# A change to a kernel

A Trainium2 kernel in raw Bass. Each change is traced through the code before it is run; then its result is given, and at the end why.

## The inputs

From the reference program:

~~~python
kernel_name = 'mk_gnn_resnorm_d4_gnn_r8_a47b42'
~~~

The reference program's inputs, by name, type and shape:

~~~text
x: float32 [6250, 96]
src: int32 [106250]
dst: int32 [106250]
edge_attr_17: float32 [106250, 17]
edge_attr_32: float32 [106250, 32]
L0_gnn_W1_msg: float32 [96, 96]
L0_gnn_W1_edge: float32 [32, 96]
L0_gnn_W1_root: float32 [96, 96]
L0_gnn_b1: float32 [96]
L0_gnn_W2_msg: float32 [96, 96]
L0_gnn_W2_edge: float32 [32, 96]
L0_gnn_W2_root: float32 [96, 96]
L0_gnn_b2: float32 [96]
L1_gnn_W1: float32 [96, 17]
L1_gnn_b1: float32 [96]
L1_gnn_W2: float32 [96, 96]
L1_gnn_b2: float32 [96]
L1_gnn_Ws: float32 [96, 96]
L1_gnn_bs: float32 [96]
L1_gnn_Wn: float32 [96, 96]
L1_gnn_bn: float32 [96]
L3_gnn_weight: float32 [96, 96]
L3_gnn_bias: float32 [96]
~~~

## The kernel

This version passes the check below. Parts that the changes do not touch are left out, as marked.

~~~python
from contextlib import ExitStack
import concourse.bass as bass
from concourse import mybir
F32 = mybir.dt.float32
BF16 = mybir.dt.bfloat16
I32 = mybir.dt.int32
ALU = mybir.AluOpType
ACT = mybir.ActivationFunctionType
AX = mybir.AxisListType
N, E, D = 6250, 106250, 96
DE32 = 32
COPIES = (0, 64, 96)
PART_AT = (0, 64, 96)
P = 128
QT = 4
Q = QT * P
CT = 4 * QT
CHUNK = CT * P
PAIRS = -(-E // (2 * CHUNK))
EP = PAIRS * 2 * CHUNK
TILES = EP // P
QUARTERS = 8 * PAIRS
GT = 5
GROUPS = 10
GPAIRS = GROUPS // 2
NT = GT * GROUPS
NP = NT * P
GN = GT * P
# ... lines 29 to 34 stand in the diff
PASSES = 6
EDGE32, EDGE17, PLAIN = "edge32", "edge17", "plain"
# ... lines 37 to 49 stand in the diff
    out_v = out.rearrange("(t p) f -> p t f", p=P)
    bn_dim = nc.vector.BN_STATS_DIM
    ctx = ExitStack()
    with ctx:
        def sb(name, shape, dt=F32):
            return ctx.enter_context(nc.sbuf_tensor(name, shape, dt))
        def sem(name):
            return ctx.enter_context(nc.semaphore(name))
        src_ix = sb("src_ix", [P, 2, CT], I32)
        gath = sb("gath", [P, 2, CT, D])
        ea = sb("ea", [P, 2, CHUNK])
# ... lines 61 to 64 left out
        msg = sb("msg", [P, 2, QT * D])
        hid = sb("hid", [D + 1, 2, Q])
        scan = sb("scan", [D, 2, CHUNK])
        back = sb("back", [P, 2, CT * D])
        hot_lo = sb("hot_lo", [P, 2, QT, P], BF16)
        hot_hi = sb("hot_hi", [P, 2, QT, NT], BF16)
        x_sb = sb("x_sb", [P, NT, D])
        r_sb = sb("r_sb", [P, NT, D])
# ... lines 73 to 83 left out
        end_ix = sb("end_ix", [P, 2, GT], I32)
        ends = sb("ends", [P, NT], I32)
        ids = sb("ids", [P, 2, TILES], I32)
        part = sb("part", [P, TILES], I32)
        lo = {k: sb(f"lo_{k}", [P, TILES], BF16) for k in ("dst", "src")}
        hi = {k: sb(f"hi_{k}", [P, TILES], BF16) for k in ("dst", "src")}
        flag = sb("flag", [P, TILES])
        keep_s = sb("keep_s", [P, TILES], BF16)
        keep_m = sb("keep_m", [P, TILES], BF16)
        deg = sb("deg", [P, NT])
        below = sb("below", [P, NT])
        tile_sum = sb("tile_sum", [P, NT])
        has = sb("has", [P, NT])
        norms = sb("norms", [P, 2, NT])
        roots = sb("roots", [P, 2, NT])
        dis, inn = norms[:, 0, :], norms[:, 1, :]
        dis2 = sb("dis2", [P, NT])
        outn = sb("outn", [P, NT])
        ident = sb("ident", [P, P])
        upper = sb("upper", [P, P])
        ones = sb("ones", [P, P])
# ... lines 105 to 110 stand in the diff
                 ("msg2", w_l0_msg2), ("root2", w_l0_root2), ("edge2", w_l0_edge2),
                 ("edge_in_b", b_edge_in), ("edge_out", w_edge_out),
                 ("self", w_self), ("neigh", w_neigh), ("l3", w_l3)]
        for name, ap in loads:
            W[name] = sb(f"w_{name}", list(ap.shape))
        banks = ctx.enter_context(nc.psum_tensor("banks", [P, 8, 512], F32))
        back_ps = [banks[:, b, 0:QT * D] for b in (0, 1)]
        w_ps = [banks[:, b, 0:QT * D] for b in (2, 3)]
        turn_ps = [banks[0:D, b, :] for b in (4, 5)]
# ... lines 120 to 128 stand in the diff
        s_seq = sem("s_seq")
        s_const = sem("s_const")
        s_split = sem("s_split")
        s_keep_made = sem("s_keep_made")
        s_keep_out = sem("s_keep_out")
        s_x = sem("s_x")
        s_ix = [sem(f"s_ix{b}") for b in (0, 1)]
        s_ea = [sem(f"s_ea{b}") for b in (0, 1)]
# ... lines 137 to 143 left out
        s_w_parts = sem("s_w_parts")
        s_w = sem("s_w")
        s_msg = sem("s_msg")
        s_turn = sem("s_turn")
        s_scan = sem("s_scan")
        s_back = sem("s_back")
# ... lines 150 to 176 stand in the diff
                pair(i, False, False)
            pair(PAIRS - 1, False, True)
        def over_groups(eng, *stages):
            def step(i, b, known):
                for stage, lag in stages:
                    g = 2 * i + b - lag if known else None
                    if not known or 0 <= g < GROUPS:
# ... lines 184 to 186 left out
            with eng.Fori(2, GPAIRS) as i:
                step(i, 0, False)
                step(i, 1, False)
            for s in range(GROUPS, GROUPS + max(lag for _, lag in stages)):
# ... lines 191 to 193 left out
        def of_group(table, i, b):
            return table[:, bass.ds((2 * i + b) * GT, GT), :]
        def spread(table, i, b):
            return table[:, bass.ds((2 * i + b) * GT, GT)].unsqueeze(2).to_broadcast([P, GT, D])
        block = ctx.enter_context(nc.Block())
        @block.sync
        def _(sp):
            for name, ap in loads:
                sp.dma_start(W[name][:, :], ap).then_inc(s_weights if name in FIRST_USED else s_more_weights, 16)
            def load_x_t(i, b, first):
                if not first:
                    sp.wait_ge(s_mm[0], 2 * i + b - 1)
                sp.dma_start(node_t[0:D, b, :], x_t[:, bass.ds((2 * i + b) * GN, GN)]).then_inc(s_nt_in[b], 16)
            def store_y(n, table):
                def group(i, b, first):
                    sp.wait_ge(s_y[n], 2 * i + b + 1)
                    sp.dma_start(of_group(table, i, b), y[:, b, :, :]).then_inc(s_table[n][b], 16)
                return group
# ... lines 212 to 217 stand in the diff
            sp.wait_ge(s_keep_out, 32)
            for p in range(PASSES):
                edge_src = {EDGE32: ea32_t, EDGE17: ea17_t}.get(KIND[p])
                keep_d = keep_max_d if IS_MAX[p] else keep_sum_d
                def loads_of_pair(i, first, last):
                    for b in (0, 1):
                        q = 8 * i + 4 * b
# ... lines 225 to 231 stand in the diff
                                if KIND[p] == EDGE17:
                                    sp.wait_ge(s_hid_ps, q - 4)
# ... lines 234 to 243 stand in the diff
                if p == 0:
                    over_groups(sp, (store_y(n, tables_v[1]), 0))
                elif p == 1:
                    def store_node(i, b, first):
                        sp.wait_ge(s_node[n], 2 * i + b + 1)
                        sp.dma_start(of_group(tables_v[2], i, b), node[:, b, :, :]).then_inc(s_table[n][b], 16)
                    over_groups(sp, (store_node, 0))
                elif p < 5:
                    def store_r(i, b, first):
                        sp.wait_ge(s_y[n], 2 * i + b + 1)
                        sp.dma_start(of_group(tables_v[p + 1], i, b), of_group(r_sb, i, b)).then_inc(s_table[n][b], 16)
                    over_groups(sp, (store_r, 0))
                else:
                    over_groups(sp, (store_y(n, out_v), 0))
            for b in (0, 1):
                sp.wait_ge(s_table[PASSES][b], 16 * GPAIRS)
        @block.gpsimd
        def _(pool):
            pool.memset(ident[:, :], 1.0)
            pool.memset(upper[:, :], 1.0)
            pool.memset(ones[:, :], 1.0)
            pool.memset(zero_row[:, :], 0.0)
            pool.iota(iota_i[:, :], [[1, P]], base=0, channel_multiplier=0).then_inc(s_const, 1)
            pool.drain()
            pool.tensor_copy(iota_b[:, :], iota_i[:, :]).then_inc(s_const, 1)
            pool.affine_select(out=ident[:, :], in_=ident[:, :], compare_op=ALU.is_equal, fill=0.0, base=0,
# ... lines 270 to 275 stand in the diff
                def gather_pair(i, first, last):
                    for b in (0, 1):
                        pool.wait_ge(s_ix[b], 16 * (PAIRS * p + i + 1))
                        for k in range(4):
                            if not first:
                                q = QUARTERS * p + 8 * i + 4 * b + k - 7
                                pool.wait_ge(s_turn if KIND[p] == PLAIN else s_msg, q)
                            pool.sem_inc(s_passed, 1)
                            for t in range(QT * k, QT * k + QT):
                                pool.indirect_dma_start(
                                    gath[:, b, t, :], None, tables[p][:, :],
                                    bass.IndirectOffsetOnAxis(ap=src_ix[:, b, t:t + 1], axis=0),
# ... lines 288 to 294 left out
                def gather_ends(i, b, first):
                    if not first:
                        pool.wait_ge({2: s_nturn, 5: s_node}.get(p, s_agg_used)[n], 2 * i + b - 1)
                    pool.tensor_copy(end_ix[:, b, :], ends[:, bass.ds((2 * i + b) * GT, GT)]).then_inc(s_end_ix[n], 1)
                    pool.wait_ge(s_end_ix[n], 2 * i + b + 1)
                    pool.sem_inc(s_passed, 1)
                    for t in range(GT):
                        pool.indirect_dma_start(
                            agg[:, b, t, :], None, rows[:, :],
                            bass.IndirectOffsetOnAxis(ap=end_ix[:, b, t:t + 1], axis=0),
                        ).then_inc(s_agg[n][b], 16)
                over_groups(pool, (gather_ends, 0))
        @block.tensor
        def _(pe):
            pe.wait_ge(s_const, 5)
            pe.wait_ge(s_weights, 16 * len(FIRST_USED))
            def products(done, b, weights):
                for to, w in zip((y_ps[b], r_ps[b]), weights):
# ... lines 313 to 315 left out
                    for t in range(GT):
                        m = pe.matmul(to[:, t * D:(t + 1) * D], node_t[0:k, b, t * P:(t + 1) * P], W[w][:, :],
                                      start=True, stop=True)
                m.then_inc(done, 1)
            def project_x(i, b, first):
                pe.wait_ge(s_nt_in[b], 16 * (i + 1))
                if not first:
                    pe.wait_ge(s_y[0], 2 * i + b - 1)
                products(s_mm[0], b, ("msg1", None))
            def root_x(i, b, first):
                pe.wait_ge(s_nt_in[b], 16 * (i + 1 + GPAIRS))
# ... lines 327 to 334 stand in the diff
                if p < 3:
                    pe.wait_ge(s_copied[p], GROUPS)
                def hidden(i, k):
                    b, at = k // 4, k % 4 * Q
                    if at == 0:
# ... lines 340 to 342 left out
                    for n in range(3):
                        m = pe.matmul(hid_ps[k % 2], w_parts[n][:, :], parts[:, b, at:at + Q],
                                      start=n == 0, stop=n == 2)
                    m.then_inc(s_hid_ps, 1)
                def edge_rows(i, k):
                    b, at = k // 4, k % 4 * Q
                    if not under(i, k, 2):
                        pe.wait_ge(s_msg, base + 8 * i + k - 1)
                    if KIND[p] == EDGE17:
                        pe.wait_ge(s_hid, 8 * i + k + 1)
                    elif at == 0:
                        pe.wait_ge(s_ea[b], 16 * (PAIRS * p + i + 1))
                    for t in range(QT):
                        if KIND[p] == EDGE17:
                            lhs, w = hid[:, k % 2, t * P:(t + 1) * P], W["edge_out"]
                        else:
                            lhs, w = ea[0:DE32, b, at + t * P:at + (t + 1) * P], W["edge1" if p == 0 else "edge2"]
                        m = pe.matmul(w_ps[k % 2][:, t * D:(t + 1) * D], lhs, w[:, :], start=True, stop=True)
                    m.then_inc(s_w, 1)
                def turn(i, k):
                    if KIND[p] == PLAIN:
                        pe.wait_ge(s_gath[k], 16 * QT * (PAIRS * p + i + 1))
# ... lines 365 to 389 left out
                def count(i, k, first, last):
# ... lines 391 to 393 left out
                    pe.wait_ge(s_hot, hist_base + 8 * i + k - 1)
# ... lines 395 to 420 left out
                if p == 0:
                    pe.wait_ge(s_deg, 1)
                    pe.matmul(pre_ps[:, 0:NT], upper[:, :], deg[:, :], start=True, stop=True)
                    pe.matmul(pre_ps[:, NT:2 * NT], ones[:, :], deg[:, :], start=True, stop=True).then_inc(s_prefix, 1)
                    pe.wait_ge(s_ends, 1)
                def turn_nodes(i, b, first):
                    if p == 2:
                        pe.wait_ge(s_agg[n][b], 16 * GT * (i + 1))
                    else:
                        pe.wait_ge(s_node[n], 2 * i + b + 1)
                    if not (first and b == 0):
                        pe.wait_ge(s_nt[n], 2 * i + b)
                    for t in range(GT):
                        m = pe.transpose(node_turn_ps[:, t * P:(t + 1) * P],
                                         agg[:, b, t, :] if p == 2 else node[:, b, t, :], ident[:, :])
                    m.then_inc(s_nturn[n], 1)
                weights = {0: ("msg2", "root2"), 1: (None, "self"), 2: ("neigh", None), 5: ("l3", None)}.get(p)
                def multiply(i, b, first):
                    pe.wait_ge(s_nt[n], 2 * i + b + 1)
                    if not first:
                        pe.wait_ge(s_copied[n], 2 * i + b - 1)
                    products(s_mm[n], b, weights)
# ... lines 443 to 445 left out
        def _(act):
            act.dma_start(part[:, :], dst_now).then_inc(s_seq, 16)
            act.dma_start(flag[:, :].bitcast(I32), dst_before).then_inc(s_seq, 16)
            act.dma_start(ids[:, 0, :], dst_t).then_inc(s_ids, 16)
            act.dma_start(ids[:, 1, :], src_t).then_inc(s_ids, 16)
            def leave_x(i, b, first):
                if not first:
                    act.wait_ge(s_table[0][b], 16 * i)
                act.wait_ge(s_mm[0], 2 * i + b + 1)
                act.activation(y[:, b, :, :], y_ps[b].rearrange("p (t f) -> p t f", f=D), ACT.Copy).then_inc(s_y[0], 1)
            def load_x_t_again(i, b, first):
                act.wait_ge(s_mm[0], GROUPS + 2 * i + b - 1)
                act.dma_start(node_t[0:D, b, :], x_t[:, bass.ds((2 * i + b) * GN, GN)]).then_inc(s_nt_in[b], 16)
            def leave_root(i, b, first):
                act.wait_ge(s_mm[0], GROUPS + 2 * i + b + 1)
                act.activation(of_group(r_sb, i, b), r_ps[b].rearrange("p (t f) -> p t f", f=D), ACT.Copy)\
                   .then_inc(s_copied[0], 1)
# ... lines 463 to 468 stand in the diff
                base = QUARTERS * p
                def hidden_relu(i, k):
                    act.wait_ge(s_hid_ps, 8 * i + k + 1)
                    if not under(i, k, 2):
                        act.wait_ge(s_w, base + 8 * i + k - 1)
                    act.activation(hid[0:D, k % 2, :], hid_ps[k % 2], ACT.Relu, bias=W["edge_in_b"][:, 0:1])\
                       .then_inc(s_hid, 1)
                def evacuate(i, k, first):
# ... lines 477 to 484 left out
                    act.activation(back[:, b, g * QT * D:(g + 1) * QT * D], back_ps[g8 % 2], ACT.Copy).then_inc(s_evac, 1)
                    if g == 3:
                        act.wait_ge(s_evac, base + 8 * i + k - LAG + 1)
                        act.dma_start(rows_v[:, bass.ds(2 * turn_i + b, 1), :].rearrange("p c x -> p (c x)"),
                                      back[:, b, :]).then_inc(s_rows[b], 16)
                def take_part(i, b, n):
                    rows_in = slice(PART_AT[n], P)
                    if n == 0:
                        act.wait_ge(s_ea[b], 16 * (2 * PAIRS + len(COPIES) * (i + 1)))
# ... lines 494 to 497 left out
                    act.activation(parts[rows_in, b, :], ea[rows_in, b, :], ACT.Copy).then_inc(s_part[n], 1)
# ... lines 499 to 522 left out
                def take_turned(i, b, first):
                    act.wait_ge(s_nturn[n], 2 * i + b + 1)
                    if not first:
                        act.wait_ge(s_mm[n], 2 * i + b - 1)
                    act.activation(node_t[0:D, b, :], node_turn_ps, ACT.Copy).then_inc(s_nt[n], 1)
                def leave(i, b, first):
                    if p == 1:
                        act.activation(of_group(x_sb, i, b), node[:, b, :, :], ACT.Copy)
                    act.wait_ge(s_mm[n], 2 * i + b + 1)
                    if p == 0:
                        if not first:
                            act.wait_ge(s_table[n][b], 16 * i)
                        act.activation(y[:, b, :, :], y_ps[b].rearrange("p (t f) -> p t f", f=D), ACT.Copy)\
                           .then_inc(s_y[n], 1)
                    act.activation(of_group(r_sb, i, b), r_ps[b].rearrange("p (t f) -> p t f", f=D), ACT.Copy)\
                       .then_inc(s_copied[n], 1)
                def deviation(i, b, first):
                    act.wait_ge(s_var[n], 2 * i + b + 1)
                    act.activation(dev[:, b, :], mean_var[:, b, :, 1], ACT.Sqrt, bias=eps[:, 0:1]).then_inc(s_dev[n], 1)
# ... lines 542 to 546 left out
                if stages:
                    over_groups(act, *stages)
        @block.vector
        def _(ve):
            ve.memset(eps[:, :], EPS)
            ve.memset(w_in[DE32:COPIES[1], :], 0.0)
# ... lines 553 to 558 stand in the diff
            ve.tensor_scalar(flag[:, :], flag[:, :], 2.0, -1.0, ALU.mult, ALU.add)
# ... lines 560 to 572 stand in the diff
                ve.tensor_copy(w_parts[n][:, :], w_in[:, :])
                ve.drain()
                if n < 2:
                    ve.tensor_tensor(w_in[:, :], w_in[:, :], w_parts[n][:, :], ALU.subtract)
            ve.memset(parts[DE32:COPIES[1], :, :], 0.0)
            ve.memset(ea[DE32:COPIES[1], :, :], 0.0).then_inc(s_w_parts, 1)
            ve.wait_ge(s_const, 5)
            ve.drain()
            for p in range(PASSES):
                base = QUARTERS * p
                keep_op, take_op = (ALU.min, ALU.max) if IS_MAX[p] else (ALU.mult, ALU.add)
                def message(i, k):
                    ve.wait_ge(s_w, base + 8 * i + k + 1)
                    ve.wait_ge(s_gath[k], 16 * QT * (PAIRS * p + i + 1))
                    if not under(i, k, 2):
                        ve.wait_ge(s_turn, base + 8 * i + k - 1)
                    ve.tensor_tensor(msg[:, k % 2, :], w_ps[k % 2],
                                     gath[:, k // 4, QT * (k % 4):QT * (k % 4) + QT, :].rearrange("p t f -> p (t f)"),
                                     ALU.add if KIND[p] == EDGE32 else ALU.mult).then_inc(s_msg, 1)
                def leave_rest(i, b, n):
                    rows_in = slice(PART_AT[n + 1], P)
                    ve.wait_ge(s_part[n], 2 * i + b + 1)
                    ve.tensor_tensor(ea[rows_in, b, :], ea[rows_in, b, :], parts[rows_in, b, :], ALU.subtract)\
                      .then_inc(s_rest[n], 1)
                def scan_quarter(i, k, first):
                    b, at = k // 4, k % 4 * Q
                    if at == 0:
# ... lines 600 to 604 left out
                    else:
                        ve.wait_ge(s_scan, base + 8 * i + k)
                        start = scan[:, b, at - 1:at] if at else scan[:, 1 - b, CHUNK - 1:CHUNK]
                    ve.wait_ge(s_turn, base + 8 * i + k + 1)
                    ve.tensor_tensor_scan(scan[:, b, at:at + Q], keep[:, b, at:at + Q], turn_ps[k % 2],
                                          start, keep_op, take_op).then_inc(s_scan, 1)
                hist_base = QUARTERS * (p // 3)
                def one_hots(i, k, first):
                    if p not in HISTOGRAM:
                        return
                    side = HISTOGRAM[p]
# ... lines 616 to 627 stand in the diff
                    leave_rest(0, 1, 0)
                if KIND[p] != PLAIN:
                    message(0, 0)
                def pair(i, first, last):
                    for k in range(8):
                        if KIND[p] != PLAIN and not (last and k == 7):
# ... lines 634 to 636 left out
                        if KIND[p] == EDGE17 and k in SPLIT_AT and not (last and k > 1):
# ... lines 638 to 640 left out
                over_pairs(ve, pair)
                if p == 0:
                    ve.wait_ge(s_hist, QUARTERS)
                    ve.tensor_copy(deg[:, :], hist_ps).then_inc(s_deg, 1)
                    ve.drain()
                    ve.tensor_scalar(norms[:, 0, :], deg[:, :], 1.0, None, ALU.add)
# ... lines 647 to 660 stand in the diff
                    ve.wait_ge(s_roots, 1)
                    ve.reciprocal(norms[:, :, :], roots[:, :, :])
                    ve.drain()
                    ve.tensor_tensor(dis2[:, :], dis, dis, ALU.mult)
                elif p == 3:
                    ve.wait_ge(s_hist, 2 * QUARTERS)
                    ve.tensor_scalar(outn[:, :], hist_ps, 1.0, None, ALU.max).then_inc(s_deg, 1)
                    ve.wait_ge(s_roots, 2)
                    ve.reciprocal(outn[:, :], roots[:, 0, :])
                    ve.drain()
# ... lines 671 to 673 left out
                if p < 3:
                    ve.wait_ge(s_copied[p], GROUPS)
                def statistics(b):
                    ve.drain()
                    for t in range(GT):
                        ve.bn_stats(moments[:, t, :], v[:, b, t, :])
                    ve.drain()
                    for t in range(GT):
                        last = ve.bn_aggr(mean_var[:, b, t, :], moments[:, t, :])
                    last.then_inc(s_var[n], 1)
                def add_and_rectify(i, b, first):
                    ve.drain()
                    ve.wait_ge(s_agg[n][b], 16 * GT * (i + 1))
                    ve.tensor_tensor(v[:, b, :, :], agg[:, b, :, :], of_group(r_sb, i, b), ALU.add)\
                      .then_inc(s_agg_used[n], 1)
                    ve.drain()
                    if p == 0:
                        if not first:
                            ve.wait_ge(s_nturn[n], 2 * i + b - 1)
                        ve.scalar_tensor_tensor(node[:, b, :, :], v[:, b, :, :], SLOPE, v[:, b, :, :],
                                                ALU.mult, ALU.max).then_inc(s_node[n], 1)
                    else:
                        ve.scalar_tensor_tensor(sq[:, :, :], v[:, b, :, :], SLOPE, v[:, b, :, :], ALU.mult, ALU.max)
                        ve.drain()
                        ve.tensor_tensor(v[:, b, :, :], sq[:, :, :], of_group(x_sb, i, b), ALU.add)
                        statistics(b)
                def dense_sum(i, b, first):
                    products_in = y_ps[b].rearrange("p (t f) -> p t f", f=D)
                    ve.drain()
                    ve.wait_ge(s_mm[n], 2 * i + b + 1)
                    if p == 2:
                        ve.tensor_tensor(v[:, b, :, :], products_in, of_group(r_sb, i, b), ALU.add)\
                          .then_inc(s_copied[n], 1)
                        ve.drain()
                        ve.scalar_tensor_tensor(v[:, b, :, :], v[:, b, :, :], 0.0, of_group(x_sb, i, b), ALU.max, ALU.add)
                    else:
                        ve.tensor_tensor(v[:, b, :, :], products_in, of_group(x_sb, i, b), ALU.add)\
                          .then_inc(s_copied[n], 1)
                    statistics(b)
                def hop(i, b, first):
                    ve.drain()
                    ve.wait_ge(s_agg[n][b], 16 * GT * (i + 1))
                    ve.tensor_tensor(v[:, b, :, :], agg[:, b, :, :], of_group(r_sb, i, b), ALU.add)\
                      .then_inc(s_agg_used[n], 1)
                    ve.drain()
                    if p == 3:
                        ve.tensor_tensor(of_group(r_sb, i, b), v[:, b, :, :], spread(dis2, i, b), ALU.mult)\
                          .then_inc(s_y[n], 1)
                    else:
                        ve.tensor_tensor(v[:, b, :, :], v[:, b, :, :], spread(dis, i, b), ALU.mult)
                        ve.drain()
                        ve.tensor_tensor(v[:, b, :, :], v[:, b, :, :], of_group(x_sb, i, b), ALU.add)
                        statistics(b)
                def scale_in(i, b, first):
                    ve.wait_ge(s_agg[n][b], 16 * GT * (i + 1))
                    if not first:
                        ve.wait_ge(s_nturn[n], 2 * i + b - 1)
                    ve.tensor_tensor(node[:, b, :, :], agg[:, b, :, :], spread(inn, i, b), ALU.mult)\
                      .then_inc(s_node[n], 1)
                def normalise(i, b, first):
                    ve.drain()
                    ve.wait_ge(s_dev[n], 2 * i + b + 1)
                    ve.reciprocal(rstd[:, :], dev[:, b, :])
                    ve.drain()
# ... lines 738 to 742 left out
                    if p == 1:
                        if not first:
                            ve.wait_ge(s_nturn[n], 2 * i + b - 1)
                            ve.wait_ge(s_copied[n], 2 * i + b - 1)
                            ve.wait_ge(s_table[n][b], 16 * i)
                        scaled(lambda t: node[:, b, t, :]).then_inc(s_node[n], 1)
                    elif p == 5:
                        if not first:
                            ve.wait_ge(s_table[n][b], 16 * i)
                        scaled(lambda t: y[:, b, t, :]).then_inc(s_y[n], 1)
                    else:
                        scaled(lambda t: x_sb[:, bass.ds((2 * i + b) * GT + t, 1), :].rearrange("p a f -> p (a f)"))
                        ve.drain()
                        ve.tensor_tensor(of_group(r_sb, i, b), of_group(x_sb, i, b),
                                         spread(dis if p == 2 else outn, i, b), ALU.mult).then_inc(s_y[n], 1)
# ... lines 758 to 763 left out
def kernel(x, src, dst, edge_attr_17, edge_attr_32, L0_gnn_W1_msg, L0_gnn_W1_edge, L0_gnn_W1_root, L0_gnn_b1,
           L0_gnn_W2_msg, L0_gnn_W2_edge, L0_gnn_W2_root, L0_gnn_b2, L1_gnn_W1, L1_gnn_b1, L1_gnn_W2, L1_gnn_b2,
           L1_gnn_Ws, L1_gnn_bs, L1_gnn_Wn, L1_gnn_bn, L3_gnn_weight, L3_gnn_bias):
    import numpy as np
    import concourse.bacc as bacc
    from concourse.bass_utils import run_bass_kernel_spmd
    def padded(a, size, fill=0):
# ... lines 771 to 783 stand in the diff
        "w_edge_out": np.vstack([np.asarray(L1_gnn_W2).T, L1_gnn_b2]),
        "w_self": np.vstack([np.asarray(L1_gnn_Ws).T, L1_gnn_bs]),
        "w_neigh": np.vstack([np.asarray(L1_gnn_Wn).T, L1_gnn_bn]),
        "w_l3": np.vstack([L3_gnn_weight, L3_gnn_bias]),
    }
    nc = bacc.Bacc("TRN2", target_bir_lowering=False, num_devices=1)
    arrays, args = {}, {}
    for name, a in inputs.items():
        a = np.ascontiguousarray(a)
        arrays[f"in_{name}"] = a
        args[name] = nc.dram_tensor(f"in_{name}", a.shape, mybir.dt.from_np(a.dtype), kind="ExternalInput").ap()
    args["out"] = nc.dram_tensor("out_x", (NP, D), F32, kind="ExternalOutput").ap()
    gnn_kernel(nc, **args)
    result = run_bass_kernel_spmd(nc, [arrays], core_ids=[0])
    return result.results[0]["out_x"][:N]
~~~

## The check

Each version is built for the chip and then run in the instruction-level simulator with its race detector on. The run must end, and the outputs must be finite and agree with the reference within bounds. A version can fail by a data race, a semaphore race, a deadlock, NaN or inf, wrong values, a read of memory that it has not written, or a refusal by the build. The simulator fills memory that was never written with NaN and refuses most reads of bytes that still belong to an earlier tile.

## Change 1, to the kernel above

~~~diff
--- before.py
+++ after.py
@@ -29,6 +29,8 @@
 GF = GT * D
 SPLIT_AT = {3: (1, 0, 0), 4: (1, 0, 1), 5: (1, 0, 2), 7: (1, 1, 0), 0: (0, 1, 1), 1: (0, 1, 2)}
 LAG = 5
+ROW = 2 * DE32 + 2
+SRC_AT, DST_AT = 2 * DE32, 2 * DE32 + 1
 BIG = 3.3895313892515355e38
 EPS = 1e-5
 SLOPE = 0.01
@@ -37,13 +39,19 @@
 KIND = [EDGE32, EDGE32, EDGE17, PLAIN, PLAIN, PLAIN]
 IS_MAX = [True, True, False, False, False, False]
 HISTOGRAM = {0: "dst", 3: "src"}
-def gnn_kernel(nc, x_nodes, x_t, src_t, dst_t, dst_now, dst_before, ea17_t, ea32_t,
+def gnn_kernel(nc, x_nodes, x_t, src_t, dst_t, dst_now, dst_before, ea17_t, ea32_t, ea17_rows, ea32_rows,
                w_l0_msg1, w_l0_root1, w_l0_edge1, w_l0_msg2, w_l0_root2, w_l0_edge2,
                w_edge_in, b_edge_in, w_edge_out, w_self, w_neigh, w_l3, out):
     tables = [nc.dram_tensor(f"table{p}", [NP, D], F32).ap() for p in range(PASSES)]
     rows = nc.dram_tensor("scanned_rows", [EP + 1, D], F32).ap()
     keep_sum_d = nc.dram_tensor("keep_sum_d", [1, EP], BF16).ap()
     keep_max_d = nc.dram_tensor("keep_max_d", [1, EP], BF16).ap()
+    ordered = nc.dram_tensor("ordered", [EP, ROW], F32).ap()
+    ordered_ea = {EDGE32: nc.dram_tensor("ordered_ea32_t", [DE32, EP], F32).ap(),
+                  EDGE17: nc.dram_tensor("ordered_ea17_t", [DE32, EP], F32).ap()}
+    ordered_src = nc.dram_tensor("ordered_src_t", [P, TILES], I32).ap()
+    ordered_dst = nc.dram_tensor("ordered_dst", [1 + EP], I32).ap()
+    dst_seq = dst_now.rearrange("p n -> (p n)").unsqueeze(0)
     rows_v = rows[0:EP, :].rearrange("(c p j) f -> p c (j f)", p=P, j=CT)
     tables_v = [t.rearrange("(t p) f -> p t f", p=P) for t in tables]
     x_v = x_nodes.rearrange("(t p) f -> p t f", p=P)
@@ -105,6 +113,22 @@
         iota_i = sb("iota_i", [P, P], I32)
         iota_b = sb("iota_b", [P, P], BF16)
         zero_row = sb("zero_row", [1, D])
+        falls = sb("falls", [P, 1])
+        unordered = sb("unordered", [P, 1], I32)
+        edge_row = sb("edge_row", [P, ROW])
+        edge_col = sb("edge_col", [2 * DE32, P])
+        dst_all = sb("dst_all", [P, P], I32)
+        dst_all_f = sb("dst_all_f", [P, P])
+        dst_f = sb("dst_f", [P, 1])
+        lower = sb("lower", [P, P])
+        one_lo = sb("one_lo", [P, P])
+        one_lo_t = sb("one_lo_t", [P, P])
+        one_hi = sb("one_hi", [P, NT])
+        place = sb("place", [P, NT])
+        rank = sb("rank", [P, 1])
+        found = sb("found", [P, 1])
+        to = sb("to", [P, 1], I32)
+        minus_one = sb("minus_one", [1, 1], I32)
         W = {}
         FIRST_USED = ("msg1", "root1")
         loads = [("msg1", w_l0_msg1), ("root1", w_l0_root1), ("edge1", w_l0_edge1),
@@ -120,9 +144,32 @@
         hid_ps = [banks[0:D, b, :] for b in (6, 7)]
         hist_ps = banks[:, 6, 0:NT]
         pre_ps = banks[:, 7, 0:2 * NT]
+        falls_ps = banks[:, 7, 0:1]
+        one_lo_ps, edge_col_ps = banks[:, 2, 0:P], banks[0:2 * DE32, 2, 0:P]
+        place_ps, count_ps = banks[:, 3, 0:NT], banks[:, 4, 0:NT]
         node_turn_ps = banks[0:D, 2:4, :].rearrange("p b c -> p (b c)")[:, 0:GN]
         y_ps = [banks[:, b, 0:GF] for b in (4, 5)]
         r_ps = [banks[:, b, 0:GF] for b in (6, 7)]
+        s_falls = sem("s_falls")
+        s_falls_sum = sem("s_falls_sum")
+        s_order = sem("s_order")
+        o_hot = sem("o_hot")
+        o_hist = sem("o_hist")
+        o_hist_all = sem("o_hist_all")
+        o_prefix = sem("o_prefix")
+        o_tile = sem("o_tile")
+        o_load = sem("o_load")
+        o_one = sem("o_one")
+        o_turn = sem("o_turn")
+        o_turned = sem("o_turned")
+        o_found = sem("o_found")
+        o_to = sem("o_to")
+        o_put = sem("o_put")
+        o_row = sem("o_row")
+        o_col_ps = sem("o_col_ps")
+        o_col = sem("o_col")
+        o_ids = sem("o_ids")
+        o_out = sem("o_out")
         s_weights = sem("s_weights")
         s_more_weights = sem("s_more_weights")
         s_ids = sem("s_ids")
@@ -150,27 +197,27 @@
         s_evac = sem("s_evac")
         s_rows = [sem(f"s_rows{b}") for b in (0, 1)]
         s_passed = sem("s_passed")
-        s_sp_passed = sem("s_sp_passed")
         s_hot = sem("s_hot")
         s_hist = sem("s_hist")
         s_deg = sem("s_deg")
         s_prefix = sem("s_prefix")
         s_ends = sem("s_ends")
         s_roots = sem("s_roots")
-        NODE = range(PASSES + 1)
+        def in_parts(name, *which):
+            return {n: sem(f"{name}_{n}") for n in which}
         s_nt_in = [sem(f"s_nt_in{b}") for b in (0, 1)]
-        s_end_ix = [sem(f"s_end_ix_{n}") for n in NODE]
-        s_agg = [[sem(f"s_agg{b}_{n}") for b in (0, 1)] for n in NODE]
-        s_agg_used = [sem(f"s_agg_used_{n}") for n in NODE]
-        s_node = [sem(f"s_node_{n}") for n in NODE]
-        s_nturn = [sem(f"s_nturn_{n}") for n in NODE]
-        s_nt = [sem(f"s_nt_{n}") for n in NODE]
-        s_mm = [sem(f"s_mm_{n}") for n in NODE]
-        s_copied = [sem(f"s_copied_{n}") for n in NODE]
-        s_y = [sem(f"s_y_{n}") for n in NODE]
-        s_var = [sem(f"s_var_{n}") for n in NODE]
-        s_dev = [sem(f"s_dev_{n}") for n in NODE]
-        s_table = [[sem(f"s_table{b}_{n}") for b in (0, 1)] for n in NODE]
+        s_end_ix = in_parts("s_end_ix", 1, 2, 3, 4, 5, 6)
+        s_agg = {n: [sem(f"s_agg{b}_{n}") for b in (0, 1)] for n in (1, 2, 3, 4, 5, 6)}
+        s_agg_used = in_parts("s_agg_used", 1, 2, 4, 5)
+        s_node = in_parts("s_node", 1, 2, 6)
+        s_nturn = in_parts("s_nturn", 1, 2, 3, 6)
+        s_nt = in_parts("s_nt", 1, 2, 3, 6)
+        s_mm = in_parts("s_mm", 0, 1, 2, 3, 6)
+        s_copied = in_parts("s_copied", 0, 1, 2, 3, 6)
+        s_y = in_parts("s_y", 0, 1, 3, 4, 5, 6)
+        s_var = in_parts("s_var", 2, 3, 5, 6)
+        s_dev = in_parts("s_dev", 2, 3, 5, 6)
+        s_table = {n: [sem(f"s_table{b}_{n}") for b in (0, 1)] for n in range(PASSES + 1)}
         def over_pairs(eng, pair):
             pair(0, True, False)
             with eng.Fori(1, PAIRS - 1) as i:
@@ -212,6 +259,42 @@
             for to in COPIES:
                 sp.dma_start(w_in[to:to + DE32, :], w_edge_in).then_inc(s_w_in, 16)
             over_groups(sp, (load_x_t, 0), (store_y(0, tables_v[0]), 1))
+            sp.wait_ge(s_order, 1)
+            out_of_order = sp.value_load(unordered[0:1, 0:1], min_val=0, max_val=1)
+            with sp.If(out_of_order > 0):
+                with sp.Fori(0, TILES) as t:
+                    sp.wait_ge(o_tile, t + 1)
+                    sp.sem_inc(s_passed, 1)
+                    tile = bass.ds(P * t, P)
+                    sp.dma_start(edge_row[:, 0:DE32], ea32_rows[tile, :]).then_inc(o_load, 16)
+                    sp.dma_start(edge_row[:, DE32:2 * DE32], ea17_rows[tile, :]).then_inc(o_load, 16)
+                    sp.dma_start(dst_all[:, :], dst_seq[0:1, tile].to_broadcast([P, P])).then_inc(o_load, 16)
+                sp.wait_ge(o_tile, TILES + 1)
+                sp.dma_start(ordered_dst[0:1].unsqueeze(0), minus_one[:, :]).then_inc(o_out, 16)
+                with sp.Fori(0, TILES) as t:
+                    sp.wait_ge(o_out, 16 + 48 * t)
+                    sp.sem_inc(s_passed, 1)
+                    sp.wait_ge(o_ids, t + 1)
+                    sp.sem_inc(s_passed, 1)
+                    tile = bass.ds(P * t, P)
+                    sp.dma_start(edge_row[:, :], ordered[tile, :]).then_inc(o_row, 16)
+                    sp.wait_ge(o_col, t + 1)
+                    sp.sem_inc(s_passed, 1)
+                    sp.dma_start(ordered_ea[EDGE32][:, tile], edge_col[0:DE32, :]).then_inc(o_out, 16)
+                    sp.dma_start(ordered_ea[EDGE17][:, tile], edge_col[DE32:2 * DE32, :]).then_inc(o_out, 16)
+                    sp.dma_start(ordered_dst[bass.ds(P * t + 1, P)].unsqueeze(1),
+                                 edge_row[:, DST_AT:DST_AT + 1].bitcast(I32)).then_inc(o_out, 16)
+                sp.wait_ge(o_ids, TILES + 1)
+                sp.dma_start(ordered_src, ids[:, 1, :]).then_inc(o_out, 16)
+                sp.wait_ge(o_out, 16 + 48 * TILES + 16)
+                sp.dma_start(part[:, :], ordered_dst[1:1 + EP].rearrange("(p n) -> p n", p=P)).then_inc(s_seq, 16)
+                sp.dma_start(flag[:, :].bitcast(I32), ordered_dst[0:EP].rearrange("(p n) -> p n", p=P)).then_inc(s_seq, 16)
+            def load_edges(to, given, ordered_here, done):
+                sp.sem_inc(s_passed, 1)
+                with sp.If(out_of_order > 0):
+                    sp.dma_start(to, ordered_here).then_inc(done, 16)
+                with sp.Else():
+                    sp.dma_start(to, given).then_inc(done, 16)
             sp.wait_ge(s_keep_made, 2)
             sp.dma_start(keep_sum_d[0, :].rearrange("(p n) -> p n", p=P), keep_s[:, :]).then_inc(s_keep_out, 16)
             sp.dma_start(keep_max_d[0, :].rearrange("(p n) -> p n", p=P), keep_m[:, :]).then_inc(s_keep_out, 16)
@@ -225,7 +308,8 @@
                         if not first:
                             for k in range(4):
                                 sp.wait_ge(s_gath[4 * b + k], 16 * QT * (PAIRS * p + i))
-                        sp.dma_start(src_ix[:, b, :], src_t[:, bass.ds(CT * (2 * i + b), CT)]).then_inc(s_ix[b], 16)
+                        tiles = bass.ds(CT * (2 * i + b), CT)
+                        load_edges(src_ix[:, b, :], src_t[:, tiles], ordered_src[:, tiles], s_ix[b])
                         at = bass.ds(CHUNK * (2 * i + b), CHUNK)
                         if edge_src is not None:
                             if not first:
@@ -234,10 +318,10 @@
                                 else:
                                     sp.wait_ge(s_w, QUARTERS * p + q - 4)
                             for to in (COPIES if KIND[p] == EDGE17 else (0,)):
-                                sp.dma_start(ea[to:to + DE32, b, :], edge_src[:, at]).then_inc(s_ea[b], 16)
+                                load_edges(ea[to:to + DE32, b, :], edge_src[:, at], ordered_ea[KIND[p]][:, at], s_ea[b])
                         if not first:
                             sp.wait_ge(s_scan, QUARTERS * p + q - 4)
-                            sp.sem_inc(s_sp_passed, 1)
+                            sp.sem_inc(s_passed, 1)
                         sp.dma_start(keep[:, b, :], keep_d[0:1, at].to_broadcast([D, CHUNK])).then_inc(s_keep[b], 16)
                 over_pairs(sp, loads_of_pair)
                 n = p + 1
@@ -270,6 +354,19 @@
                                pattern=[[-1, P]], channel_multiplier=1).then_inc(s_const, 1)
             pool.affine_select(out=upper[:, :], in_=upper[:, :], compare_op=ALU.is_ge, fill=0.0, base=0,
                                pattern=[[1, P]], channel_multiplier=-1).then_inc(s_const, 1)
+            pool.wait_ge(s_order, 1)
+            out_of_order = pool.value_load(unordered[0:1, 0:1], min_val=0, max_val=1)
+            with pool.If(out_of_order > 0):
+                pool.memset(minus_one[:, :], -1)
+                pool.drain()
+                pool.sem_inc(o_tile, 1)
+                with pool.Fori(0, TILES) as t:
+                    pool.wait_ge(o_to, t + 1)
+                    pool.sem_inc(s_passed, 1)
+                    pool.indirect_dma_start(ordered[:, :], bass.IndirectOffsetOnAxis(ap=to[:, 0:1], axis=0),
+                                            edge_row[:, :], None).then_inc(o_put, 16)
+                    pool.wait_ge(o_put, 16 * t + 16)
+                    pool.sem_inc(o_tile, 1)
             for p in range(PASSES):
                 for b in (0, 1):
                     pool.wait_ge(s_table[p][b], 16 * GPAIRS)
@@ -327,8 +424,33 @@
                 if not first:
                     pe.wait_ge(s_copied[0], 2 * i + b - 1)
                 products(s_mm[0], b, (None, "root1"))
+            pe.wait_ge(s_falls, 1)
+            pe.matmul(falls_ps, ones[:, :], falls[:, :], start=True, stop=True).then_inc(s_falls_sum, 1)
             over_groups(pe, (project_x, 0))
             over_groups(pe, (root_x, 0))
+            pe.wait_ge(s_order, 1)
+            out_of_order = pe.value_load(unordered[0:1, 0:1], min_val=0, max_val=1)
+            with pe.If(out_of_order > 0):
+                pe.wait_ge(s_y[0], GROUPS)
+                pe.wait_ge(s_copied[0], GROUPS)
+                with pe.Fori(0, QUARTERS) as q:
+                    pe.wait_ge(o_hot, q + 1)
+                    for t in range(QT):
+                        m = pe.matmul(hist_ps, hot_lo[:, 0, t, :], hot_hi[:, 0, t, :], start=t == 0, stop=t == QT - 1)
+                    m.then_inc(o_hist, 1)
+                pe.wait_ge(o_hist_all, 1)
+                pe.matmul(pre_ps[:, 0:NT], upper[:, :], place[:, :], start=True, stop=True)
+                pe.matmul(pre_ps[:, NT:2 * NT], ones[:, :], place[:, :], start=True, stop=True).then_inc(o_prefix, 1)
+                with pe.Fori(0, TILES) as t:
+                    pe.wait_ge(o_one, t + 1)
+                    pe.transpose(one_lo_ps, one_lo[:, :], ident[:, :]).then_inc(o_turn, 1)
+                    pe.matmul(count_ps, one_lo[:, :], one_hi[:, :], start=True, stop=True)
+                    pe.wait_ge(o_turned, t + 1)
+                    pe.matmul(place_ps, one_lo_t[:, :], place[:, :], start=True, stop=True).then_inc(o_found, 1)
+                with pe.Fori(0, TILES) as t:
+                    pe.wait_ge(o_row, 16 * t + 16)
+                    pe.sem_inc(s_passed, 1)
+                    pe.transpose(edge_col_ps, edge_row[:, 0:2 * DE32], ident[:, :]).then_inc(o_col_ps, 1)
             pe.wait_ge(s_more_weights, 16 * (len(loads) - len(FIRST_USED)))
             for p in range(PASSES):
                 base = QUARTERS * p
@@ -463,6 +585,15 @@
             over_groups(act, (leave_x, 0))
             over_groups(act, (load_x_t_again, 0), (leave_root, 1))
             act.dma_start(x_sb[:, :, :], x_v).then_inc(s_x, 16)
+            act.wait_ge(s_order, 1)
+            out_of_order = act.value_load(unordered[0:1, 0:1], min_val=0, max_val=1)
+            with act.If(out_of_order > 0):
+                with act.Fori(0, TILES) as t:
+                    act.wait_ge(o_turn, t + 1)
+                    act.activation(one_lo_t[:, :], one_lo_ps, ACT.Copy).then_inc(o_turned, 1)
+                with act.Fori(0, TILES) as t:
+                    act.wait_ge(o_col_ps, t + 1)
+                    act.activation(edge_col[:, :], edge_col_ps, ACT.Copy).then_inc(o_col, 1)
             act.wait_ge(s_const, 5)
             act.dma_start(rows[EP:EP + 1, :], zero_row[:, :]).then_inc(s_rows[1], 16)
             for p in range(PASSES):
@@ -553,6 +684,78 @@
             ve.memset(hid[D:D + 1, :, :], 1.0)
             ve.memset(node_t[D:D + 1, :, :], 1.0).then_inc(s_const, 1)
             ve.wait_ge(s_seq, 32)
+            ve.tensor_tensor(keep_s[:, :], part[:, :], flag[:, :].bitcast(I32), ALU.is_lt)
+            ve.drain()
+            ve.tensor_reduce(falls[:, :], keep_s[:, :], AX.X, ALU.max).then_inc(s_falls, 1)
+            ve.wait_ge(s_falls_sum, 1)
+            ve.tensor_scalar(unordered[:, :], falls_ps, 0.5, None, ALU.is_gt).then_inc(s_order, 1)
+            def split_ids(n, k):
+                tile_ids, place_ids = (back[:, b, 0:TILES].bitcast(I32) for b in (0, 1))
+                ve.tensor_scalar(tile_ids, ids[:, n, :], 7, None, ALU.arith_shift_right)
+                ve.tensor_scalar(place_ids, ids[:, n, :], P - 1, None, ALU.bitwise_and)
+                ve.drain()
+                ve.tensor_copy(hi[k][:, :], tile_ids)
+                ve.tensor_copy(lo[k][:, :], place_ids)
+                ve.drain()
+            def quarter_hots(side, h, q):
+                at = bass.ds(q * QT, QT)
+                ve.tensor_tensor(hot_lo[:, h, :, :], lo[side][:, at].unsqueeze(2).to_broadcast([P, QT, P]),
+                                 iota_b[:, :].unsqueeze(1).to_broadcast([P, QT, P]), ALU.is_equal)
+                return ve.tensor_tensor(hot_hi[:, h, :, :], hi[side][:, at].unsqueeze(2).to_broadcast([P, QT, NT]),
+                                        iota_b[:, 0:NT].unsqueeze(1).to_broadcast([P, QT, NT]), ALU.is_equal)
+            def edges_below(prefix_ps):
+                ve.tensor_copy(tile_sum[:, :], prefix_ps[:, NT:2 * NT])
+                ve.drain()
+                ve.tensor_tensor_scan(below[:, :], ones[:, 0:NT], tile_sum[:, :], 0.0, ALU.mult, ALU.add)
+                ve.drain()
+                ve.tensor_tensor(below[:, :], below[:, :], tile_sum[:, :], ALU.subtract)
+                ve.drain()
+                ve.tensor_tensor(below[:, :], below[:, :], prefix_ps[:, 0:NT], ALU.add)
+                ve.drain()
+            ve.wait_ge(s_const, 5)
+            ve.wait_ge(s_order, 1)
+            out_of_order = ve.value_load(unordered[0:1, 0:1], min_val=0, max_val=1)
+            with ve.If(out_of_order > 0):
+                ve.wait_ge(s_ids, 32)
+                split_ids(0, "dst")
+                ve.memset(place[:, :], 0.0)
+                with ve.Fori(0, QUARTERS) as q:
+                    quarter_hots("dst", 0, q).then_inc(o_hot, 1)
+                    ve.wait_ge(o_hist, q + 1)
+                    ve.tensor_tensor(place[:, :], place[:, :], hist_ps, ALU.add)
+                    ve.drain()
+                ve.tensor_scalar(lower[:, :], upper[:, :], -1.0, 1.0, ALU.mult, ALU.add).then_inc(o_hist_all, 1)
+                ve.wait_ge(o_prefix, 1)
+                edges_below(pre_ps)
+                ve.tensor_tensor(place[:, :], below[:, :], place[:, :], ALU.subtract)
+                ve.drain()
+                with ve.Fori(0, TILES) as t:
+                    ve.wait_ge(o_load, 48 * t + 48)
+                    for n, at in ((0, DST_AT), (1, SRC_AT)):
+                        ve.tensor_copy(edge_row[:, at:at + 1].bitcast(I32), ids[:, n, bass.ds(t, 1)])
+                    ve.tensor_scalar(one_lo[:, :], iota_b[:, :], lo["dst"][:, bass.ds(t, 1)], None, ALU.is_equal)
+                    ve.tensor_scalar(one_hi[:, :], iota_b[:, 0:NT], hi["dst"][:, bass.ds(t, 1)], None, ALU.is_equal)\
+                      .then_inc(o_one, 1)
+                    ve.tensor_copy(dst_all_f[:, :], dst_all[:, :])
+                    ve.tensor_copy(dst_f[:, :], ids[:, 0, bass.ds(t, 1)])
+                    ve.drain()
+                    ve.scalar_tensor_tensor(dst_all_f[:, :], dst_all_f[:, :], dst_f[:, 0:1], lower[:, :],
+                                            ALU.is_equal, ALU.mult)
+                    ve.drain()
+                    ve.tensor_reduce(rank[:, :], dst_all_f[:, :], AX.X, ALU.add)
+                    ve.wait_ge(o_found, t + 1)
+                    ve.tensor_tensor(below[:, :], place_ps, one_hi[:, :], ALU.mult)
+                    ve.tensor_tensor(place[:, :], place[:, :], count_ps, ALU.add)
+                    ve.drain()
+                    ve.tensor_reduce(found[:, :], below[:, :], AX.X, ALU.add)
+                    ve.drain()
+                    ve.tensor_tensor(to[:, :], found[:, :], rank[:, :], ALU.add).then_inc(o_to, 1)
+                ve.sem_inc(o_ids, 1)
+                with ve.Fori(0, TILES) as t:
+                    ve.wait_ge(o_row, 16 * t + 16)
+                    ve.tensor_copy(ids[:, 0, bass.ds(t, 1)], edge_row[:, DST_AT:DST_AT + 1].bitcast(I32))
+                    ve.tensor_copy(ids[:, 1, bass.ds(t, 1)], edge_row[:, SRC_AT:SRC_AT + 1].bitcast(I32)).then_inc(o_ids, 1)
+                ve.wait_ge(s_seq, 64)
             ve.tensor_tensor(flag[:, :], part[:, :], flag[:, :].bitcast(I32), ALU.is_equal)
             ve.drain()
             ve.tensor_copy(keep_s[:, :], flag[:, :]).then_inc(s_keep_made, 1)
@@ -560,13 +763,9 @@
             ve.drain()
             ve.tensor_scalar(keep_m[:, :], flag[:, :], BIG, None, ALU.mult).then_inc(s_keep_made, 1)
             ve.wait_ge(s_ids, 32)
-            for n, k in enumerate(("dst", "src")):
-                ve.drain()
-                ve.tensor_scalar(part[:, :], ids[:, n, :], 7, None, ALU.arith_shift_right)
-                ve.tensor_scalar(ids[:, n, :], ids[:, n, :], P - 1, None, ALU.bitwise_and)
-                ve.drain()
-                ve.tensor_copy(hi[k][:, :], part[:, :])
-                ve.tensor_copy(lo[k][:, :], ids[:, n, :])
+            ve.drain()
+            split_ids(0, "dst")
+            split_ids(1, "src")
             ve.wait_ge(s_w_in, 16 * len(COPIES))
             for n in range(3):
                 ve.drain()
@@ -616,12 +815,7 @@
                     h = k % 2
                     if not (first and k < 2):
                         ve.wait_ge(s_hist, hist_base + 8 * i + k - 1)
-                    at = bass.ds((8 * i + k) * QT, QT)
-                    ve.tensor_tensor(hot_lo[:, h, :, :], lo[side][:, at].unsqueeze(2).to_broadcast([P, QT, P]),
-                                     iota_b[:, :].unsqueeze(1).to_broadcast([P, QT, P]), ALU.is_equal)
-                    ve.tensor_tensor(hot_hi[:, h, :, :], hi[side][:, at].unsqueeze(2).to_broadcast([P, QT, NT]),
-                                     iota_b[:, 0:NT].unsqueeze(1).to_broadcast([P, QT, NT]), ALU.is_equal)\
-                      .then_inc(s_hot, 1)
+                    quarter_hots(side, h, 8 * i + k).then_inc(s_hot, 1)
                 if KIND[p] == EDGE17:
                     leave_rest(0, 0, 0)
                     leave_rest(0, 0, 1)
@@ -647,14 +841,7 @@
                     ve.tensor_scalar(norms[:, 1, :], deg[:, :], 1.0, None, ALU.max).then_inc(s_deg, 1)
                     ve.tensor_scalar(has[:, :], deg[:, :], 0.5, None, ALU.is_gt)
                     ve.wait_ge(s_prefix, 1)
-                    ve.tensor_copy(tile_sum[:, :], pre_ps[:, NT:2 * NT])
-                    ve.drain()
-                    ve.tensor_tensor_scan(below[:, :], ones[:, 0:NT], tile_sum[:, :], 0.0, ALU.mult, ALU.add)
-                    ve.drain()
-                    ve.tensor_tensor(below[:, :], below[:, :], tile_sum[:, :], ALU.subtract)
-                    ve.drain()
-                    ve.tensor_tensor(below[:, :], below[:, :], pre_ps[:, 0:NT], ALU.add)
-                    ve.drain()
+                    edges_below(pre_ps)
                     ve.scalar_tensor_tensor(below[:, :], below[:, :], -1.0 - EP, has[:, :], ALU.add, ALU.mult)
                     ve.drain()
                     ve.tensor_scalar(ends[:, :], below[:, :], float(EP), None, ALU.add).then_inc(s_ends, 1)
@@ -771,13 +958,14 @@
         a = np.asarray(a)
         return np.concatenate([a, np.full((size - a.shape[0],) + a.shape[1:], fill, a.dtype)])
     src, dst = padded(src, EP, NP - 1), padded(dst, EP, NP - 1)
+    ea17, ea32 = padded(edge_attr_17, EP), padded(edge_attr_32, EP)
     x = padded(x, NP)
     before = np.concatenate([np.full((1,), -1, dst.dtype), dst[:-1]])
     inputs = {
         "x_nodes": x, "x_t": x.T,
         "src_t": src.reshape(TILES, P).T, "dst_t": dst.reshape(TILES, P).T,
         "dst_now": dst.reshape(P, TILES), "dst_before": before.reshape(P, TILES),
-        "ea17_t": padded(padded(edge_attr_17, EP).T, DE32), "ea32_t": padded(edge_attr_32, EP).T,
+        "ea17_t": padded(ea17.T, DE32), "ea32_t": ea32.T, "ea17_rows": padded(ea17.T, DE32).T, "ea32_rows": ea32,
         "w_l0_msg1": L0_gnn_W1_msg, "w_l0_root1": np.vstack([L0_gnn_W1_root, L0_gnn_b1]), "w_l0_edge1": L0_gnn_W1_edge,
         "w_l0_msg2": L0_gnn_W2_msg, "w_l0_root2": np.vstack([L0_gnn_W2_root, L0_gnn_b2]), "w_l0_edge2": L0_gnn_W2_edge,
         "w_edge_in": padded(np.asarray(L1_gnn_W1).T, DE32), "b_edge_in": np.asarray(L1_gnn_b1)[:, None],
~~~

### Trace

1. The diff, in order.
- Constants: `ROW = 66`, `SRC_AT`, `DST_AT`.
- DRAM: `ordered`, `ordered_ea`, `ordered_src`, `ordered_dst`; two new inputs `ea17_rows`, `ea32_rows`.
- SBUF: `falls` through `minus_one`.
- PSUM views: `falls_ps` (bank 7, column 0), `one_lo_ps` and `edge_col_ps` (bank 2), `place_ps` (bank 3), `count_ps` (bank 4).
- Semaphores: `s_falls`, `s_falls_sum`, `s_order`, twenty `o_*`-style counters; per-pass lists become dicts; `s_sp_passed` removed.
- sync: a conditional reorder section; `load_edges` picks a source by `out_of_order`.
- gpsimd: conditional scatter.
- tensor: the `falls_ps` matmul before `project_x`, then a conditional section after `root_x`.
- scalar: conditional copies.
- vector: fall detection, `split_ids`, `quarter_hots`, `edges_below`, conditional counting sort; the old split loop is removed.
- host: row-major edge attributes.

2. Semaphore dicts: can a key be missing? `n = p + 1`. `s_agg_used` is taken for p = 0, 1, 3, 4, so n = 1, 2, 4, 5: present. `s_node` for p = 0, 1, 5 gives 1, 2, 6: present. `s_nturn` and `s_nt` for p = 0, 1, 2, 5 give 1, 2, 3, 6: present. `s_var` and `s_dev` for p = 1, 2, 4, 5 give 2, 3, 5, 6: present. `s_copied` and `s_mm` need 0, 1, 2, 3, 6; `s_y` needs 0, 1, 3, 4, 5, 6. All present. The old set was 14 × 7 = 98; the new set is 71. With `s_sp_passed` gone 28 are freed and 23 are added, so the count falls.

3. Fall detection on VectorE. `s_seq` reaches 32 when both act loads have landed. `keep_s` = `part < before` by partition row, drain, `tensor_reduce` max into `falls` with `s_falls` 1. The first `before` is -1 and the padding is NP-1 = 6399, the greatest id, so a nondecreasing `dst` gives zeros. The unchanged kernel scans segments of equal neighbours and passes, so sorted input, and the untaken branch, is the likely case. `keep_s` is overwritten later by the same engine after drains and after the wait on `s_falls_sum`; that closes.

4. The fall sum on TensorE. `pe.wait_ge(s_falls, 1)`, then
`pe.matmul(falls_ps, ones[:, :], falls[:, :], start=True, stop=True).then_inc(s_falls_sum, 1)`. `ones` is ordered by `s_const` 5. The output covers 128 partitions, one column, of bank 7. VectorE then does `ve.wait_ge(s_falls_sum, 1)` and `ve.tensor_scalar(unordered[:, :], falls_ps, ...)`, which increments `s_order`. The read is ordered after the matmul. What orders the next writer of bank 7 after the read?

5. The next writers on TensorE. `over_groups(pe, (project_x, 0))` writes `y_ps`, banks 4 and 5. Then `over_groups(pe, (root_x, 0))` writes `r_ps = [banks[:, b, 0:GF] for b in (6, 7)]`. Group 0 (i = 0, b = 0) goes to bank 6. Group 1 (i = 0, b = 1) goes to bank 7, columns 0 to 479, including column 0. Its waits: `s_nt_in[1]` at 16 × (0 + 1 + 5) = 96; `s_copied[0]` only when not first. `pe.wait_ge(s_order, 1)` stands after both `over_groups` calls.

6. Could another chain carry the VectorE read to that matmul? `s_nt_in[1]` = 96 needs five sync loads by `load_x_t` and the first by `load_x_t_again`. The sync loads wait on `s_mm[0]`, a TensorE count. `load_x_t_again` waits for `s_mm[0]` at GROUPS + 2i + b - 1 = 10 for i = 0, b = 1. `project_x` waits on `s_y[0]`, which ScalarE raises in `leave_x` after `s_mm[0]` and `s_table[0][b]`. The latter comes from sync's `store_y`, which waits on `s_y[0]`. This closed ring of PE, ACT and SP contains no VectorE increment after `s_falls`. `s_const` 5 includes only a VectorE memset issued before the fall detection. The lines of `products` and `over_groups` that are left out are unchanged text, and cannot wait on `s_order`, a new name. So nothing orders the read of `falls_ps` with the write by group 1 of `root_x`.

7. Does elapsed time close it? Ten projection groups with DMA round trips lie between, so the read will probably come first in time. Elapsed time is no ordering: the check's detector asks for one, and the Trainium skill's PSUM page says two engines on the same bank and quadrant must be guarded by semaphore, whatever the address. Here even the same bytes are shared, column 0 of every partition. A late VectorE would read a root product instead of a fall count. The pair exists on the sorted path too, since it lies outside every `If`.

8. Remaining places. `unordered` is written once, and all five `value_load` calls follow a wait on `s_order`. `split_ids` uses `back` as scratch: TILES = 832 fits 1536 columns, and ScalarE writes `back` only after scans that VectorE issues later. Removed `ids` and `part` rewriting leaves no later reader of the old contents in the printed lines. `edges_below(pre_ps)` repeats the removed lines with the drains intact. `load_edges` increments `done` by 16 on either arm, so the later counts match. For `s_passed`, the printed lines show only increments.

9. The conditional section on sorted input is skipped on every engine consistently, since all read the same flag. Inside it, `pe.wait_ge(s_y[0], GROUPS)` and `s_copied[0]` guard banks 4 and 6 to 7, so bank reuse was considered there, but only after `root_x`. SBUF growth is about 4 KiB per partition; the total cannot be formed, as allocations are left out.

10. Weighing: no deadlock, missing key or unwritten read appears on the sorted path. The unguarded pair, VectorE reading bank 7 and `root_x` group 1 writing bank 7, is present in every run and would be met before the first pass. The forecast is a data race reported on PSUM.

Verdict before the run: it fails with a data race (chance of passing: 8 in 100).

### Result

The version failed with a data race.

~~~text
PsumBankConflict: PSUM bank conflict (core 0): PE WRITE(banks) and the earlier DVE READ(banks) both use PSUM bank 7, partitions 0-31, and nothing orders them: the earlier instruction is DVE instruction #7 and engine PE is only synchronized with DVE instructions through #6.
Prior Instruction I-9168 : DVE TensorScalarPtr wait:S[s_falls_sum]>=1 out=[dt.int32@unordered_set:[[1, 128], [1, 1]]] in=[dt.float32@banks_set+3584:[[4096, 128], [1, 1]], 0.5] op0=AluOpType.is_gt reverse0=False op1=AluOpType.bypass reverse1=False apply_transpose=False is_tensor_scalar_addr=False is_scalar_tensor_tensor=False is_tensor_tensor_scan=False negate_second_output=False  update:S[s_order]++1
Current Instruction I-4712 :  PE Matmult wait:S[s_nt_in1]>=96 out=[dt.float32@banks_set+3584:[[4096, 128], [1, 96]]] in=[dt.float32@w_root1_set:[[96, 97], [1, 96]], dt.float32@node_t_set+640:[[1280, 97], [1, 128]]] start_tensor_calc=True stop_tensor_calc=True tile_size=(128, 128) tile_position=(0, 0) 
~~~

## Trying a fix

Steps 4 to 6 found this fault: I-9168 is the `unordered` comparison reading `falls_ps`, and I-4712 is `root_x` group 1, with its `s_nt_in1` wait for 96, writing bank 7. TensorE must wait for `s_order` before `root_x`. Waiting there leaves `project_x`, on banks 4 and 5, free to proceed.

~~~diff
--- before.py
+++ after.py
@@ -428,4 +428,5 @@
             pe.matmul(falls_ps, ones[:, :], falls[:, :], start=True, stop=True).then_inc(s_falls_sum, 1)
             over_groups(pe, (project_x, 0))
+            pe.wait_ge(s_order, 1)
             over_groups(pe, (root_x, 0))
             pe.wait_ge(s_order, 1)
~~~

`s_order` rises when the comparison completes, so every later bank 7 write on TensorE follows that read. VectorE reaches it needing only `s_seq` and `s_falls_sum`; the latter is raised before the new wait, so no cycle forms. The later wait still guards the `value_load`. No space or count changes. What remains is a second fault that this early stop hid, in the conditional loads or in left-out lines; the printed pairs look ordered. Chance of passing: 82 in 100.

The patched version passed the check.

The run confirms that a wait on `s_order` ahead of `root_x` is enough for the check; the patched version was not run on a chip. The patch cures the fault and keeps the whole change. It orders slightly more than the fault needs: group 0 of `root_x` writes bank 6, yet now waits too. The later `pe.wait_ge(s_order, 1)` adds no order. The printed lines show no other place to mend.

## Why change 1 failed

The rule is the one on the Trainium skill's PSUM page: guard PSUM by semaphore per bank × quadrant. The original kernel had the same `root_x`, but no early VectorE read of that bank, so nothing had to be ordered there. On a chip, an overlap would raise `PSUM_COLLISION` and could spoil the flag. Ten projection groups and DMAs come between, so actual overlap looks unlikely; not run.

The trace in hindsight. The forecast was right, and by the true cause. Steps 5 and 6 decided it.

Two counts are false. Step 1 says "twenty `o_*`-style counters"; the diff declares 17. Step 2 says "23 are added"; it is 17 plus `s_falls`, `s_falls_sum` and `s_order`, so 20. With 28 freed the total still falls.

Step 8's claim that ScalarE writes `back` after VectorE's later scans leans on left-out lines of `evacuate`. The pass of the patched version shows no fault on the path the test took; whether the conditional branch ran is not printed.

To carry over. When a change borrows a PSUM bank early for a small result, check that the next access by another engine to that bank and quadrant is ordered after the read, by a wait on the reader's semaphore or through a chain of waits; a wait placed after that access does not order it.
